# A change to a kernel

A Trainium2 kernel in Tile. Each change is traced through the code before it is run; then its result is given, and at the end why.

## The inputs

From the reference program:

~~~python
kernel_name = 'mk_xattn_ffn_d2_seqx_r4_9ff374'
~~~

The reference program's inputs, by name, type and shape:

~~~text
x: float32 [2, 512, 1024]
ctx_4096: float32 [2, 1024, 1024]
mask_BxSxS2_ff0: float32 [2, 512, 1024]
L0_xattn_x1_scale: float32 [1]
L0_xattn_x1_zp: float32 [1]
L0_xattn_x2_scale: float32 [1]
L0_xattn_x2_zp: float32 [1]
L0_ffn_W: float32 [1024, 1024]
L0_ffn_b: float32 [1024]
L0_ffn_A: float32 [8, 16, 1024]
L0_ffn_B: float32 [8, 1024, 16]
L0_ffn_router_W: float32 [8, 1024]
L0_ffn_router_b: float32 [8]
L1_xattn_wq: float32 [1024, 4096]
L1_xattn_wk: float32 [1024, 1024]
L1_xattn_wv: float32 [1024, 1024]
L1_xattn_wo: float32 [4096, 1024]
L1_ffn_W_up: float32 [1024, 1024]
L1_ffn_gate_w: float32 [4, 1024]
L1_ffn_expert_bias: float32 [4]
L1_ffn_lora_A: float32 [4, 8, 1024]
L1_ffn_lora_B: float32 [4, 1024, 8]
~~~

## The kernel

This version passes the check below.

~~~python
from contextlib import ExitStack
from itertools import chain
import numpy as np
import concourse.bass as bass
import concourse.tile as tile
from concourse import mybir
from concourse._compat import with_exitstack
from concourse.bass import ts
from concourse.masks import make_identity
F32 = mybir.dt.float32
BF16 = mybir.dt.bfloat16
AF = mybir.ActivationFunctionType
ALU = mybir.AluOpType
AX = mybir.AxisListType
P = 128
B, S, D = 2, 512, 1024
S2 = 1024
NH, NKV, DH = 32, 8, 128
GRP = NH // NKV
E0, R0 = 8, 16
E1, R1 = 4, 8
Q_START, Q_END = 179, S - 1
LORA_SCALING = 2.0
EPS = 1e-5
QMAX = 255.0
RND = 12582912.0
QMID = 128.0
NT = S // P
NC = D // P
NKT = S2 // P
HALF = 512
ATT_SCALE = float(np.float32(1.0) / np.sqrt(np.float32(DH)))
@with_exitstack
def decoder_kernel(
    ctx: ExitStack,
    tc: tile.TileContext,
    x_in: bass.AP,
    ctx_in: bass.AP,
    ctxT_in: bass.AP,
    maskT_in: bass.AP,
    qparams: dict,
    w0T: bass.AP,
    b0: bass.AP,
    a0T: bass.AP,
    bl0T: bass.AP,
    r0T: bass.AP,
    rb0: bass.AP,
    wq: bass.AP,
    wk: bass.AP,
    wv: bass.AP,
    wo: bass.AP,
    wupT: bass.AP,
    gaT: bass.AP,
    ebias: bass.AP,
    bl1T: bass.AP,
    cos_in: bass.AP,
    sin_in: bass.AP,
    out: bass.AP,
):
    nc = tc.nc
    const = ctx.enter_context(tc.tile_pool(name="const", bufs=1))
    sb = ctx.enter_context(tc.tile_pool(name="sb", bufs=1))
    ps = ctx.enter_context(tc.tile_pool(name="ps", bufs=2, space=bass.MemoryType.PSUM))
    dr = ctx.enter_context(tc.tile_pool(name="dr", bufs=1, space=bass.MemoryType.DRAM))
    n_tiles = [0]
    def new(shape, tag, bufs, dtype=F32):
        n_tiles[0] += 1
        return sb.tile(list(shape), dtype, tag=tag, name=f"{tag}_{n_tiles[0]}", bufs=bufs)
    def u8(shape, dtype=F32):
        return new(shape, "u8", 14, dtype)
    def u4(shape, dtype=F32):
        return new(shape, "u4", 17, dtype)
    def u2(shape, dtype=F32):
        return new(shape, "u2", 10, dtype)
    def small(shape):
        return new(shape, "small", 16)
    def ps_wide():
        n_tiles[0] += 1
        return ps.tile([P, D], F32, tag="wide", name=f"wide_{n_tiles[0]}", bufs=2)
    def ps_b(shape=(P, HALF), dtype=F32):
        n_tiles[0] += 1
        return ps.tile(list(shape), dtype, tag="b", name=f"b_{n_tiles[0]}", bufs=4)
    def ps_tr():
        return ps_b((P, 4, P))
    def spill(shape, name):
        return dr.tile(list(shape), F32, tag=name, name=name, bufs=1)
    ident = const.tile([P, P], F32, name="ident")
    make_identity(nc, ident)
    eps_t = const.tile([P, 1], F32, name="eps_t")
    nc.gpsimd.memset(eps_t, EPS)
    prefer = const.tile([P, E1], F32, name="prefer")
    for e in range(E1):
        nc.gpsimd.memset(prefer[:, e : e + 1], float(E1 - e))
    sel = const.tile([P, E0], F32, name="sel")
    nc.vector.tensor_reduce(sel, ident.rearrange("p (e r) -> p e r", r=R0), AX.X, ALU.add)
    qp = {}
    for name, ap in qparams.items():
        t = const.tile([P, 1], F32, name=f"qp_{name}")
        nc.gpsimd.dma_start(t, ap.partition_broadcast(P))
        qp[name] = t
    for side in ("x1", "x2"):
        t = const.tile([P, 1], F32, name=f"qp_inv_{side}")
        nc.vector.reciprocal(t, qp[f"{side}_scale"])
        qp[f"{side}_inv"] = t
    c_x1 = const.tile([P, 1], F32, name="c_x1")
    c_x2 = const.tile([P, 1], F32, name="c_x2")
    for c_t, side in ((c_x1, "x1"), (c_x2, "x2")):
        nc.vector.tensor_scalar(c_t, qp[f"{side}_zp"], -1.0, QMID, ALU.mult, ALU.add)
    kc2 = const.tile([P, 1], F32, name="kc2")
    nc.vector.tensor_scalar_mul(kc2, c_x2, float(D))
    s12 = const.tile([P, 1], F32, name="s12")
    nc.vector.tensor_tensor(s12, qp["x1_scale"], qp["x2_scale"], ALU.mult)
    ident_b = const.tile([P, P], BF16, name="ident_b")
    nc.vector.tensor_copy(ident_b, ident)
    ones_b = const.tile([P, P], BF16, name="ones_b")
    nc.vector.memset(ones_b, 1.0)
    rb_t = const.tile([P, E0], F32, name="rb_t")
    nc.gpsimd.dma_start(rb_t, rb0.partition_broadcast(P))
    eb_t = const.tile([P, E1], F32, name="eb_t")
    nc.gpsimd.dma_start(eb_t, ebias.partition_broadcast(P))
    r0_t = const.tile([P, NC, E0], F32, name="r0_t")
    nc.gpsimd.dma_start(r0_t, r0T.rearrange("(c p) e -> p c e", p=P))
    NGA = E1 + E1 * R1
    ga_t = const.tile([P, NC, NGA], F32, name="ga_t")
    nc.gpsimd.dma_start(ga_t, gaT.rearrange("(c p) e -> p c e", p=P))
    cos_t = [const.tile([P, HALF], F32, name="cos_t"), None]
    sin_t = [const.tile([P, HALF], F32, name="sin_t"), None]
    evac = [0]
    def copy_out(dst, src):
        evac[0] += 1
        if evac[0] % 2:
            nc.scalar.copy(dst, src)
        else:
            nc.vector.tensor_copy(dst, src)
    def moments(x_t, mv):
        stats = small([P, 2, 6])
        for i in range(2):
            nc.vector.bn_stats(stats[:, i, :], x_t[:, ts(i, HALF)])
        nc.vector.bn_aggr(mv, stats)
    def scaled(x_t, mean, rstd):
        h = u4([P, D])
        nc.vector.tensor_scalar(h, x_t, mean, rstd, ALU.subtract, ALU.mult)
        return h
    def layernorm(x_t):
        mv = small([P, 2])
        moments(x_t, mv)
        rstd = small([P, 1])
        nc.scalar.activation(rstd, mv[:, 1:2], AF.Sqrt, bias=eps_t)
        nc.vector.reciprocal(rstd, rstd)
        return scaled(x_t, mv[:, 0:1], rstd)
    def all_moments(b):
        mv, ready = small([P, NT, 2]), []
        for t in range(NT):
            moments(rows(b, t), mv[:, t, :])
            yield ready
        rstd = small([P, NT])
        nc.scalar.activation(rstd, mv[:, :, 1], AF.Sqrt, bias=eps_t)
        yield ready
        nc.vector.reciprocal(rstd, rstd)
        ready += [(mv[:, t, 0:1], rstd[:, t : t + 1]) for t in range(NT)]
        yield ready
    def quantized(dst, src, side):
        nc.vector.tensor_scalar(
            src, src, qp[f"{side}_inv"], qp[f"{side}_zp"], ALU.mult, ALU.add
        )
        nc.vector.tensor_scalar(src, src, 0.0, QMAX, ALU.max, ALU.min)
        nc.vector.tensor_scalar(dst, src, RND, RND + QMID, ALU.add, ALU.subtract)
    def transposed(src, dsts):
        tr = ps_wide().rearrange("p (i n) -> p i n", n=P)
        for i in range(NC):
            nc.tensor.transpose(tr[:, i, :], src[:, ts(i, P)], ident)
        nc.scalar.copy(dsts[0], tr[:, 0:4, :])
        nc.vector.tensor_copy(dsts[1], tr[:, 4:8, :])
    def rope(dst, acc, half, scale):
        for _ in rope_steps(dst, acc, half, scale):
            pass
    def rope_steps(dst, acc, half, scale):
        rot = u2([P, HALF])
        nc.scalar.activation(rot[0:64, :], acc[64:128, :], AF.Copy, scale=scale)
        nc.scalar.activation(rot[64:128, :], acc[0:64, :], AF.Copy, scale=scale)
        yield
        nc.vector.scalar_tensor_tensor(
            dst, acc, scale, cos_t[half], ALU.mult, ALU.mult
        )
        nc.vector.tensor_tensor(rot, rot, sin_t[half], ALU.mult)
        nc.vector.tensor_tensor(dst, dst, rot, ALU.add)
    def left_sums(eng, *args):
        return last_of(left_steps(eng, *args))
    def right_sums(eng, *args):
        return last_of(right_steps(eng, *args))
    def last_of(steps):
        for result in steps:
            pass
        return result
    def left_steps(eng, a11, a12, a21, a22, fresh):
        s1 = fresh()
        eng.tensor_tensor(s1, a21, a22, ALU.add)
        yield
        s2 = fresh()
        eng.tensor_tensor(s2, s1, a11, ALU.subtract)
        yield
        eng.tensor_tensor(a21, a11, a21, ALU.subtract)
        yield
        s4 = fresh()
        eng.tensor_tensor(s4, a12, s2, ALU.subtract)
        yield [a11, a12, s4, a22, s1, s2, a21]
    def right_steps(eng, b11, b12, b21, b22, fresh):
        t1 = fresh()
        eng.tensor_tensor(t1, b12, b11, ALU.subtract)
        yield
        t2 = fresh()
        eng.tensor_tensor(t2, b22, t1, ALU.subtract)
        yield
        eng.tensor_tensor(b12, b22, b12, ALU.subtract)
        yield
        t4 = fresh()
        eng.tensor_tensor(t4, b21, t2, ALU.subtract)
        yield [b11, b21, b22, t4, t1, t2, b12]
    def seven(product, emit):
        banks = {}
        for i in (1, 2, 6, 7, 5, 4, 3):
            first = {2: 1, 4: 7, 3: 5}.get(i, i)
            if i == first:
                banks[i] = ps_b()
            acc = banks[first]
            product(i, acc, i == first)
            if i == 1:
                u, c22, c21 = u2([P, HALF]), None, None
                nc.scalar.copy(u, acc)
            elif i == 2:
                emit(0, 0, acc)
            elif i == 6:
                nc.vector.tensor_tensor(u, u, acc, ALU.add)
            elif i == 7:
                c22 = u2([P, HALF])
                nc.vector.tensor_tensor(c22, u, acc, ALU.add)
            elif i == 5:
                nc.vector.tensor_tensor(c22, c22, acc, ALU.add)
                emit(1, 1, c22)
            elif i == 4:
                c21 = u2([P, HALF])
                nc.vector.tensor_tensor(c21, u, acc, ALU.add)
                emit(1, 0, c21)
            else:
                nc.vector.tensor_tensor(u, u, acc, ALU.add)
                emit(0, 1, u)
            yield
    def seven_onto(product, place, order=(1, 6, 2, 7, 5, 4, 3)):
        banks = {}
        for i in order:
            first = {2: 1, 4: 7, 3: 5}.get(i, i)
            if i == first:
                banks[i] = ps_b()
            acc = banks[first]
            product(i, acc, i == first)
            if i == 1:
                u = u2([P, HALF])
                nc.scalar.copy(u, acc)
            elif i == 6:
                nc.vector.tensor_tensor(u, u, acc, ALU.add)
            else:
                c = place(*{2: (0, 0), 7: (1, 1), 5: (1, 1), 4: (1, 0), 3: (0, 1)}[i])
                nc.vector.tensor_tensor(c, c, acc, ALU.add)
                if i != 2 and i != 7:
                    nc.gpsimd.tensor_tensor(c, c, u, ALU.add)
            yield
    def pair(a, b):
        for _ in range(2):
            next(a)
            yield
            next(b)
            yield
        yield from a
        yield from b
    def weave(main, side, every, skip=0):
        for i, _ in enumerate(main):
            if i >= skip and (i - skip) % every == 0:
                next(side, None)
    def advance(stretches, n):
        for _ in range(n):
            next(stretches)
    def accumulate(acc, pairs, start):
        for k, (lhsT, rhs) in enumerate(pairs):
            nc.tensor.matmul(
                acc,
                lhsT,
                rhs,
                start=start and k == 0,
                stop=k == len(pairs) - 1,
                skip_group_check=True,
            )
    def quad_weights(dram, q):
        raw = []
        for mh in range(2):
            for ch in range(2):
                w = u4([P, 4, 256])
                nc.sync.dma_start(w, dram[q, mh, ch])
                raw.append(w)
        return quad_sums(raw)
    def quad_sums(raw):
        return left_sums(nc.vector, *raw, lambda: u4([P, 4, 256]))
    x = [None] * B
    def rows(b, t):
        return x[b][t // 2][:, t % 2, :]
    def halves():
        return [u8([P, 2, D]) for _ in range(2)]
    kT_d = [[spill([P, S2], f"kT{b}_{g}") for g in range(NKV)] for b in range(B)]
    v_d = [[spill([P, NKT, 256], f"v{b}_{g}") for g in range(NKV // 2)] for b in range(B)]
    x_d = [[spill([P, 2, D], f"x{b}_{i}") for i in range(2)] for b in range(B)]
    q_d = [[spill([P, S], f"q{b}_{hd}") for hd in range(NH)] for b in range(B)]
    wo_d = [{i: spill([P, 2, HALF], f"wo{g}_{i}") for i in (4, 5, 6, 7)} for g in range(NKV)]
    def context_quarter(b, ch, kh, queue):
        t = u8([P, 4, HALF])
        queue.dma_start(
            t,
            ctxT_in[b, ts(ch, 4 * P), ts(kh, HALF)].rearrange("(c p) n -> p c n", p=P),
        )
        return t
    def context_sums(quarters):
        return right_sums(nc.vector, *quarters, lambda: u8([P, 4, HALF]))
    def quantized_product(b):
        x[b] = halves()
        for t in range(NT):
            nc.sync.dma_start(rows(b, t), x_in[b, ts(t, P), :])
        q2 = [u8([P, 4, D], BF16) for _ in range(2)]
        for k in range(NKT):
            c_t = u4([P, D])
            nc.sync.dma_start(c_t, ctx_in[b, ts(k, P), :])
            quantized(q2[k // 4][:, k % 4, :], c_t, "x2")
            if k % 2:
                yield
        x1T = u8([P, NC, S], BF16)
        rsum, l1s = [], []
        def turned(t):
            tr = ps_wide().bitcast(BF16)[:, 0 : NC * P].rearrange("p (c n) -> p c n", c=NC)
            for c in range(NC):
                nc.tensor.transpose(tr[:, c, :], l1s[t][:, ts(c, P)], ident_b)
            copy_out(x1T[:, :, ts(t, P)], tr)
        for t in range(NT):
            h = layernorm(rows(b, t))
            l1 = u2([P, D], BF16)
            quantized(l1, h, "x1")
            r = small([P, 1])
            nc.scalar.activation(h, l1, AF.Copy, accum_out=r)
            nc.vector.tensor_scalar(r, r, c_x2, None, ALU.mult)
            rsum.append(r)
            l1s.append(l1)
            if t > 1:
                turned(t - 2)
            yield
        turned(NT - 2)
        yield
        turned(NT - 1)
        cs = ps_wide()
        for n in range(2):
            for k in range(NKT):
                nc.tensor.matmul(
                    cs[:, ts(n, HALF)],
                    ones_b,
                    q2[k // 4][:, k % 4, ts(n, HALF)],
                    start=(k == 0),
                    stop=(k == NKT - 1),
                )
        csum = u4([P, D])
        nc.vector.tensor_scalar(csum, cs, kc2, c_x1, ALU.add, ALU.mult)
        yield
        for t in range(NT):
            acc = ps_wide()
            for n in range(2):
                for c in range(NC):
                    nc.tensor.matmul(
                        acc[:, ts(n, HALF)],
                        x1T[:, c, ts(t, P)],
                        q2[c // 4][:, c % 4, ts(n, HALF)],
                        start=(c == 0),
                        stop=(c == NC - 1),
                    )
            y = u4([P, D])
            nc.vector.scalar_tensor_tensor(y, acc, rsum[t], csum, ALU.add, ALU.add)
            xs = rows(b, t)
            nc.vector.scalar_tensor_tensor(xs, y, s12, xs, ALU.mult, ALU.add)
            yield
    def keys(b, q, ctx_ops, w):
        def group(m):
            def product(i, acc, start):
                accumulate(
                    acc,
                    [(w[i - 1][:, c, ts(m, P)], ctx_ops[i - 1][:, c, :]) for c in range(4)],
                    start,
                )
            def emit(i, j, src):
                dst = u2([P, HALF]) if (i, j) == (0, 0) else src
                rope(dst, src, j, 1.0)
                nc.sync.dma_start(kT_d[b][4 * q + 2 * i + m][:, ts(j, HALF)], dst)
            return seven(product, emit)
        return group(0), group(1)
    def values(b, q, ctx_ops, w):
        def blocks(kp):
            def product(i, acc, start):
                for n in range(2):
                    accumulate(
                        acc[:, ts(n, 256)],
                        [
                            (ctx_ops[i - 1][:, c, ts(2 * kp + n, P)], w[i - 1][:, c, :])
                            for c in range(4)
                        ],
                        start and n == 0,
                    )
            def emit(i, j, src):
                if (i, j) == (0, 0):
                    dst = u2([P, HALF])
                    nc.scalar.copy(dst, src)
                    src = dst
                nc.sync.dma_start(
                    v_d[b][2 * q + i][:, 4 * j + 2 * kp : 4 * j + 2 * kp + 2, :],
                    src.rearrange("p (k n) -> p k n", k=2),
                )
            return seven(product, emit)
        return blocks(0), blocks(1)
    def transposed_norm(b, places, ready=None):
        h = None
        for t in range(NT + 1):
            ahead = None
            if t < NT:
                ahead = scaled(rows(b, t), *ready[t]) if ready else layernorm(rows(b, t))
            if t:
                transposed(h, [places[j][t - 1] for j in range(2)])
            h = ahead
            yield
    def normed(b, tile, n, ready=None):
        if n == 2:
            hs = [tile([P, 4, S]) for _ in range(2)]
            quarters = [[hs[ch][:, :, ts(th, 256)] for ch in range(2)] for th in range(2)]
        else:
            quarters = [[tile([P, 4, 256]) for _ in range(2)] for _ in range(2)]
        steps = transposed_norm(
            b,
            [[quarters[t // 2][j][:, :, ts(t % 2, P)] for t in range(NT)] for j in range(2)],
            ready,
        )
        return quarters, steps
    def token_sums(quarters, fresh):
        return left_sums(
            nc.vector, quarters[0][0], quarters[0][1], quarters[1][0], quarters[1][1], fresh
        )
    def chunk(quarters, c, t):
        return quarters[t // 2][c // 4][:, c % 4, ts(t % 2, P)]
    def matrix(dram, tile, n):
        parts = []
        for i in range(4 // n):
            quarters = []
            for ch in range(2):
                for nh in range(2):
                    t = tile([P, n, HALF])
                    nc.sync.dma_start(
                        t,
                        dram[4 * P * ch + n * P * i : 4 * P * ch + n * P * (i + 1), ts(nh, HALF)].rearrange(
                            "(c p) n -> p c n", p=P
                        ),
                    )
                    quarters.append(t)
            parts.append(right_sums(nc.vector, *quarters, lambda: tile([P, n, HALF])))
        return lambda i, c: parts[c // n][i - 1][:, c % n, :]
    def linear(b, h_ops, w_ops, tT, bl):
        def blocks(s):
            lora = {2: (0, 0), 4: (1, 0), 5: (1, 1), 3: (2, 1)}
            def product(i, acc, start):
                pairs = [
                    (h_ops[i - 1][:, c, ts(s, P)], w_ops(i, c))
                    for c in range(4)
                ]
                if i in lora:
                    th, nh = lora[i]
                    pairs.append((tT()[th][:, ts(s, P)], bl[:, ts(nh, HALF)]))
                accumulate(acc, pairs, start)
            return seven_onto(
                product,
                lambda i, j: rows(b, 2 * i + s)[:, ts(j, HALF)],
                (1, 2, 6, 7, 5, 4, 3),
            )
        return pair(blocks(0), blocks(1))
    def split_tokens(tT, diff):
        nc.vector.tensor_tensor(diff, tT[:, 0:256], tT[:, 256:S], ALU.subtract)
        return tT[:, 0:256], tT[:, 256:S], diff
    def routed(b, quarters, a_t, b_t, result):
        for t in range(NT):
            nc.gpsimd.tensor_tensor(rows(b, t), rows(b, t), b_t, ALU.add)
        qm = small([P, 2, NC])
        for j in range(2):
            cs = slice(4 * j, 4 * j + 4)
            nc.vector.tensor_reduce(
                qm[:, 0, cs], quarters[0][j][:, :, Q_START:], AX.X, ALU.add
            )
            nc.vector.tensor_reduce(
                qm[:, 1, cs], quarters[1][j][:, :, : Q_END - 256], AX.X, ALU.add
            )
        nc.vector.tensor_tensor(qm[:, 0, :], qm[:, 0, :], qm[:, 1, :], ALU.add)
        nc.vector.tensor_scalar_mul(qm[:, 0, :], qm[:, 0, :], 1.0 / (Q_END - Q_START))
        yield
        yield
        racc = ps_b()
        for c in range(NC):
            nc.tensor.matmul(
                racc[:, :E0],
                qm[:, 0, c : c + 1].to_broadcast([P, P]),
                r0_t[:, c, :],
                start=(c == 0),
                stop=(c == NC - 1),
            )
        lg = small([P, E0])
        nc.vector.tensor_tensor(lg, racc[:, :E0], rb_t, ALU.add)
        nmx = small([P, 1])
        nc.vector.tensor_reduce(nmx, lg, AX.X, ALU.max, negate=True)
        ssum = small([P, 1])
        nc.scalar.activation(lg, lg, AF.Exp, bias=nmx, accum_out=ssum)
        nc.vector.reciprocal(ssum, ssum)
        nc.vector.tensor_tensor(lg, lg, sel, ALU.mult)
        rt = small([P, 1])
        nc.vector.tensor_reduce(rt, lg, AX.X, ALU.add)
        nc.vector.tensor_scalar(rt, rt, ssum, LORA_SCALING, ALU.mult, ALU.mult)
        yield
        yield
        yield
        tacc = ps_b()
        for th in range(2):
            for c in range(NC):
                nc.tensor.matmul(
                    tacc[:, ts(th, 256)],
                    a_t[:, c, :],
                    quarters[th][c // 4][:, c % 4, :],
                    start=(c == 0),
                    stop=(c == NC - 1),
                )
        tT, diff = u2([P, S]), u2([P, 256])
        nc.vector.tensor_scalar(tT, tacc, rt, None, ALU.mult)
        result[b] = split_tokens(tT, diff)
        yield
    def queries(q, h_ops, w, later=None):
        def head(m):
            def product(i, acc, start):
                accumulate(
                    acc,
                    [(w[i - 1][:, c, ts(m, P)], h_ops[i - 1][:, c, :]) for c in range(4)],
                    start,
                )
            def finish(i, j, src):
                dst = u2([P, HALF]) if (i, j) == (0, 0) else src
                yield from rope_steps(dst, src, 0, ATT_SCALE)
                nc.sync.dma_start(q_d[j][4 * q + 2 * i + m], dst)
            def emit(i, j, src):
                steps = finish(i, j, src)
                next(steps)
                if later is None:
                    next(steps, None)
                else:
                    later.append(steps)
            return seven(product, emit)
        return head(0), head(1)
    def output_sums(g):
        raw = []
        for kh in range(2):
            t = u8([P, 2, 2, HALF])
            nc.sync.dma_start(
                t,
                wo[ts(2 * g + kh, 2 * P), :].rearrange("(i p) (j n) -> p j i n", p=P, j=2),
            )
            raw.append(t)
        sums = u8([P, 2, 2, HALF])
        places = iter([sums[:, 0], sums[:, 1], raw[1][:, 0]])
        ops = right_sums(
            nc.vector, raw[0][:, 0], raw[0][:, 1], raw[1][:, 0], raw[1][:, 1], lambda: next(places)
        )
        for i in (4, 5, 6, 7):
            nc.sync.dma_start(wo_d[g][i], ops[i - 1])
    def output_operand(g, i):
        t = u4([P, 2, HALF])
        if i < 4:
            kh, nh = {1: (0, 0), 2: (1, 0), 3: (1, 1)}[i]
            nc.sync.dma_start(
                t,
                wo[ts(2 * g + kh, 2 * P), ts(nh, HALF)].rearrange("(i p) n -> p i n", p=P),
            )
        else:
            nc.sync.dma_start(t, wo_d[g][i])
        return t
    def over_partitions(src, op, negate=False):
        src = src.rearrange("p (q t) -> p t q", t=NT)
        tr = ps_wide()[:, 0:HALF].rearrange("p (t q) -> p t q", t=NT)
        for t in range(NT):
            nc.tensor.transpose(tr[:, t, :], src[:, t, :], ident)
        r = small([P, NT])
        nc.vector.tensor_reduce(r, tr, AX.X, op, negate=negate)
        return r
    def to_row(col):
        n_tiles[0] += 1
        row = dr.tile([S], F32, tag="row", name=f"row_{n_tiles[0]}", bufs=8)
        nc.scalar.dma_start(row.rearrange("(p t) -> p t", t=NT), col)
        return row
    def from_row(row):
        t = u2([P, S])
        nc.scalar.dma_start(t, row.partition_broadcast(P))
        return t
    mask = [None] * 4
    class Head:
        def __init__(self, n, kv, oT):
            self.b, self.hd = n // NH, n % NH
            self.kT, self.v = kv
            self.oT = oT
            self.qT = u2([P, S])
            nc.sync.dma_start(self.qT, q_d[self.b][self.hd])
            self.e = []
        def scores(self, j):
            if j % 2 == 0:
                self.e.append(u8([P, 4, S]))
            sc = ps_wide()
            for n in range(2):
                nc.tensor.matmul(
                    sc[:, ts(n, HALF)],
                    self.kT[:, ts(2 * j + n, P)],
                    self.qT,
                    start=True,
                    stop=True,
                )
            if self.hd == 0:
                mask[j] = u4([P, 2, S])
                nc.sync.dma_start(
                    mask[j],
                    maskT_in[self.b, ts(j, 2 * P), :].rearrange("(k p) q -> p k q", p=P),
                )
            js = slice(2 * (j % 2), 2 * (j % 2) + 2)
            nc.vector.tensor_tensor(
                self.e[j // 2][:, js, :], sc.rearrange("p (k q) -> p k q", k=2), mask[j], ALU.add
            )
        def tree(self):
            e = self.e
            m = self.m = u4([P, 2, S])
            nc.vector.tensor_tensor(m, e[0][:, 0:2, :], e[0][:, 2:4, :], ALU.max)
            yield
            nc.vector.tensor_tensor(m, m, e[1][:, 0:2, :], ALU.max)
            yield
            nc.vector.tensor_tensor(m, m, e[1][:, 2:4, :], ALU.max)
            yield
            nc.vector.tensor_tensor(m[:, 0, :], m[:, 0, :], m[:, 1, :], ALU.max)
            yield
        def turn_maximum(self):
            self.nmx = over_partitions(self.m[:, 0, :], ALU.max, True)
            self.nmx = to_row(self.nmx)
        def turn_sum(self):
            den = over_partitions(self.d[:, 0, :], ALU.add)
            nc.vector.reciprocal(den, den)
            self.den = to_row(den)
        def place_maximum(self):
            self.nmf = ps_b()
            nc.scalar.copy(self.nmf, self.nmx)
        def exponential(self, j):
            e = self.e[j]
            nc.vector.tensor_tensor(
                e, e, self.nmf.unsqueeze(1).to_broadcast([P, 4, S]), ALU.add
            )
            nc.scalar.activation(e, e, AF.Exp)
            if j == 0:
                d = self.d = u4([P, 2, S])
                nc.gpsimd.tensor_tensor(d, e[:, 0:2, :], e[:, 2:4, :], ALU.add)
            else:
                d = self.d
                nc.gpsimd.tensor_tensor(d, d, e[:, 0:2, :], ALU.add)
                nc.gpsimd.tensor_tensor(d, d, e[:, 2:4, :], ALU.add)
                nc.gpsimd.tensor_tensor(d[:, 0, :], d[:, 0, :], d[:, 1, :], ALU.add)
        def attend(self, j):
            if j == 0:
                self.acc = ps_b()
            for k in range(4 * j, 4 * j + 4):
                nc.tensor.matmul(
                    self.acc,
                    self.v[:, k, :],
                    self.e[j][:, k % 4, :],
                    start=(k == 0),
                    stop=(k == NKT - 1),
                )
            if j:
                nc.scalar.copy(self.oT, self.acc)
        def normalize(self):
            nc.gpsimd.tensor_tensor(self.oT, self.oT, self.den, ALU.mult)
    def projection(b, o_ops, w_ops):
        for s in range(2):
            def product(i, acc, start):
                accumulate(
                    acc,
                    [(o_ops[i - 1][:, h, ts(s, P)], w_ops[i][:, h, :]) for h in range(2)],
                    start,
                )
            yield from seven_onto(product, lambda i, j: rows(b, 2 * i + s)[:, ts(j, HALF)])
    def attention(extra):
        total = B * NH
        heads, outs, kv = {}, {}, {}
        stretches = iter(())
        def begin(n):
            if n >= total:
                return
            gg = n // GRP
            if gg not in kv:
                b, g = gg // NKV, gg % NKV
                kT = u4([P, S2])
                nc.sync.dma_start(kT, kT_d[b][g])
                v = u4([P, NKT, DH])
                nc.sync.dma_start(v, v_d[b][g // 2][:, :, ts(g % 2, DH)])
                kv[gg] = kT, v
                outs[gg] = u8([P, GRP, S])
            heads[n] = Head(n, kv[gg], outs[gg][:, n % GRP, :])
        begin(0)
        for n in range(-2, total + GRP + 1):
            new, mid, old = heads.get(n + 2), heads.get(n + 1), heads.get(n)
            begin(n + 3)
            if new:
                for j in range(4):
                    new.scores(j)
            yield
            if n - 1 in heads:
                heads.pop(n - 1).normalize()
            if n == GRP - 1 or n == NH:
                x[n // NH] = halves()
                for t, d in zip(x[n // NH], x_d[n // NH]):
                    nc.sync.dma_start(t, d)
            if GRP <= n <= total and n % GRP == 0:
                oT = outs.pop(n // GRP - 1)
                sums = u8([P, 3, 2, 256])
                places = iter(range(3))
                o_ops = left_sums(
                    nc.gpsimd,
                    oT[:, 0:2, 0:256],
                    oT[:, 2:4, 0:256],
                    oT[:, 0:2, 256:S],
                    oT[:, 2:4, 256:S],
                    lambda: sums[:, next(places)],
                )
                following = n // GRP - 1, o_ops
            tree = new.tree() if new else iter(())
            k = (n - 1) % GRP
            if n > GRP and k == 0:
                gg, o_ops = following
                stretches = projection(gg // NKV, o_ops, dict(w_ops))
            for _ in range(3 + k % 2):
                next(stretches, None)
                next(tree, None)
            if n > GRP and gg + 1 < B * NKV:
                for i in {2: (1, 6, 2), 3: (7, 5, 4, 3)}.get(k, ()):
                    w_ops[i] = output_operand((gg + 1) % NKV, i)
            for _ in range(extra.pop(n, 0)):
                next(extra["products"])
                next(tree, None)
            if n == GRP:
                w_ops = {i: output_operand(0, i) for i in (1, 6, 2, 7, 5, 4, 3)}
            for steps in (tree, *extra["later"]):
                for _ in steps:
                    pass
            extra["later"].clear()
            yield
            if mid:
                mid.place_maximum()
            if old:
                old.turn_sum()
                old.attend(0)
            if mid:
                mid.exponential(0)
            if old:
                old.den = from_row(old.den)
            if new:
                new.turn_maximum()
            if mid:
                mid.exponential(1)
            if new:
                new.nmx = from_row(new.nmx)
            if old:
                old.attend(1)
            yield
    def gated(quarters):
        zT, diff = u2([P, S]), u2([P, 256])
        gaccs = []
        for t in range(NT):
            if t % 2 == 0:
                gacc2 = ps_b((P, 2, 256))
            gacc = gacc2[:, t % 2]
            for c in range(NC):
                nc.tensor.matmul(
                    gacc[:, :NGA],
                    chunk(quarters, c, t),
                    ga_t[:, c, :],
                    start=(c == 0),
                    stop=(c == NC - 1),
                )
            gaccs.append(gacc)
        zs = []
        for t, gacc in enumerate(gaccs):
            lg = small([P, E1])
            nc.vector.tensor_tensor(lg, gacc[:, :E1], eb_t, ALU.add)
            mx = small([P, 1])
            nc.vector.tensor_reduce(mx, lg, AX.X, ALU.max)
            nc.vector.tensor_scalar(lg, lg, mx, None, ALU.is_equal)
            nc.vector.tensor_tensor(lg, lg, prefer, ALU.mult)
            nc.vector.tensor_reduce(mx, lg, AX.X, ALU.max)
            nc.vector.tensor_scalar(lg, lg, mx, None, ALU.is_equal)
            if t % 2 == 0:
                z2 = u2([P, 2, P])
                nc.gpsimd.memset(z2, 0.0)
            z = z2[:, t % 2]
            nc.vector.tensor_tensor(
                z[:, : E1 * R1].rearrange("p (e r) -> p e r", r=R1),
                gacc[:, E1:NGA].rearrange("p (e r) -> p e r", r=R1),
                lg.unsqueeze(2).to_broadcast([P, E1, R1]),
                ALU.mult,
            )
            zs.append(z)
        yield
        tr = ps_tr()
        for t, z in enumerate(zs):
            nc.tensor.transpose(tr[:, t, :], z, ident)
        nc.vector.tensor_copy(zT, tr.rearrange("p t n -> p (t n)"))
        yield split_tokens(zT, diff)
    ctx.enter_context(tc.manual_schedule(engines={mybir.EngineType.PE}))
    wk_raw = [[u4([P, 4, 256]) for _ in range(4)] for _ in range(2)]
    ctx_raw = [u8([P, 4, HALF]) for _ in range(4)]
    def load_weight(q, mh, ch):
        nc.sync.dma_start(wk_raw[q][2 * mh + ch], wk[q, mh, ch])
    def load_context(queue, ch, kh, cs):
        queue.dma_start(
            ctx_raw[2 * ch + kh][:, cs, :],
            ctxT_in[0, ts(ch, 4 * P), ts(kh, HALF)].rearrange("(c p) n -> p c n", p=P)[:, cs, :],
        )
    for c in range(4):
        cs = slice(c, c + 1)
        nc.sync.dma_start(wk_raw[0][0][:, cs, :], wk[0, 0, 0][:, cs, :])
        load_context(nc.scalar, 0, 0, cs)
    load_weight(0, 0, 1)
    load_context(nc.scalar, 1, 0, slice(0, 2))
    load_context(nc.sync, 1, 0, slice(2, 4))
    load_weight(1, 0, 0)
    load_weight(1, 0, 1)
    nc.sync.dma_start(cos_t[0], cos_in[:, 0:HALF])
    nc.sync.dma_start(sin_t[0], sin_in[:, 0:HALF])
    for ch in range(2):
        load_weight(0, 1, ch)
        load_context(nc.sync, ch, 1, slice(0, 4))
    late = u4([P, 2, HALF])
    nc.sync.dma_start(late[:, 0, :], cos_in[:, HALF:S2])
    nc.sync.dma_start(late[:, 1, :], sin_in[:, HALF:S2])
    cos_t[1], sin_t[1] = late[:, 0, :], late[:, 1, :]
    for ch in range(2):
        load_weight(1, 1, ch)
    ctx_ops = [ctx_raw[0], ctx_raw[2]] + [None] * 5
    w = [wk_raw[q][0:2] + [None] * 5 for q in range(2)]
    first = [keys(0, q, ctx_ops, w[q]) for q in range(2)]
    with tc.manual_schedule(engines={mybir.EngineType.DVE}):
        rights = right_steps(nc.vector, *ctx_raw, lambda: u8([P, 4, HALF]))
        lefts = left_steps(nc.vector, *wk_raw[0], lambda: u4([P, 4, 256]))
        advance(rights, 2)
        advance(lefts, 2)
        for g in first[0]:
            next(g)
        next(first[0][0])
        next(rights)
        next(lefts)
        next(first[0][1])
        w[0][:] = next(lefts)
        ctx_ops[:] = next(rights)
        for _ in range(2):
            for g in first[1]:
                next(g)
    w[1][:] = quad_sums(wk_raw[1])
    side = chain(quantized_product(0), quantized_product(1))
    for b in range(B):
        if b == 1:
            ctx_raw = [context_quarter(1, ch, kh, nc.scalar) for ch in range(2) for kh in range(2)]
            w = quad_weights(wk, 0)
            ctx_ops = context_sums(ctx_raw)
        for i, stage in enumerate((keys, keys, values, values)):
            if b == 0 and i < 2:
                main = chain(*first[i])
            else:
                main = pair(*stage(b, i % 2, ctx_ops, w))
            weave(main, side, 2, 8 if b == 0 and i == 0 else 0)
            if i < 3 and (b, i) != (0, 0):
                w = quad_weights((wk, wv)[(i + 1) // 2], (i + 1) % 2)
            if i == 1 and b == 1:
                for _ in side:
                    pass
                ab_t = u8([P, 2, D])
                a_t, b_t = ab_t[:, 0].rearrange("p (c m) -> p c m", c=NC), ab_t[:, 1]
                nc.sync.dma_start(a_t, a0T.rearrange("(c p) m -> p c m", p=P))
                nc.gpsimd.dma_start(b_t, b0.partition_broadcast(P))
                tT = [None] * B
                hs, steps = normed(0, u8, 2)
                side = chain(steps, routed(0, hs, a_t, b_t, tT))
    for _ in side:
        pass
    def eights():
        places = (t[:, 2 * i : 2 * i + 2, :] for t in (u8([P, 4, S]), u8([P, 4, S])) for i in range(2))
        return lambda: next(places).rearrange("p c (i n) -> p (c i) n", i=2)
    hb = [[], []]
    def query_norm(b):
        hb[b] = [u8([P, 4, S]) for _ in range(2)]
        return transposed_norm(
            b, [[hb[b][j][:, :, ts(t, P)] for t in range(NT)] for j in range(2)]
        )
    bl_t = u8([P, D])
    nc.sync.dma_start(bl_t, bl0T)
    w_ops = matrix(w0T, u4, 2)
    for b in range(B):
        main = linear(b, token_sums(hs, eights()), w_ops, lambda: tT[b], bl_t)
        if b == 0:
            hs, steps = normed(1, u8, 2)
            side = chain(steps, routed(1, hs, a_t, b_t, tT))
        else:
            side = query_norm(0)
        weave(main, side, 1 + b, 3)
        for _ in side:
            pass
    def put_away(b):
        for t, d in zip(x[b], x_d[b]):
            nc.sync.dma_start(d, t)
    put_away(0)
    w = [quad_weights(wq, 0), quad_weights(wq, 1)]
    side = query_norm(1)
    h_ops = [hb[0][0], hb[0][1]] + [None] * 5
    early = [head for q in range(2) for head in queries(q, h_ops, w[q])]
    for _ in range(2):
        for head in early:
            next(head)
            next(side, None)
    put_away(1)
    h_ops[:] = right_sums(
        nc.vector, hb[0][0], hb[1][0], hb[0][1], hb[1][1], lambda: u8([P, 4, HALF])
    )
    later = []
    for q in range(NH // 4):
        heads = (
            early[2 * q : 2 * q + 2]
            if q < 2
            else queries(q, h_ops, w, later if q == NH // 4 - 1 else None)
        )
        main = chain(*heads) if q < 2 else pair(*heads)
        for g in ((0,), (1,), (2,), (3,), (4,), (5,), (6, 7), ())[q]:
            output_sums(g)
        if q < NH // 4 - 1:
            for _ in main:
                pass
            if q > 0:
                w = quad_weights(wq, q + 1)
    extra = {-2: 3, -1: 2, 0: 2, 1: 2, 2: 2, 3: 2, 4: 1}
    steps = attention({**extra, "products": main, "later": later})
    with tc.manual_schedule(
        engines={
            mybir.EngineType.DVE,
            mybir.EngineType.Activation,
            mybir.EngineType.Pool,
        }
    ):
        for _ in range(3 * (B * NH - 5)):
            next(steps)
        stats = all_moments(0)
        for _ in range(NT):
            for _ in range(2):
                next(steps)
            ready = next(stats)
            next(steps)
        next(steps)
        next(stats)
        next(steps)
        next(stats)
        hs, norms = normed(0, u8, 2, ready)
        next(norms)
        next(steps)
    for _ in range(2):
        next(steps)
        for _ in range(2):
            next(steps)
            next(norms)
    gates = gated(hs)
    next(gates)
    for _ in range(2):
        next(steps)
    zTs = [next(gates), None]
    bl_t = u4([P, D])
    nc.sync.dma_start(bl_t, bl1T)
    w_ops = matrix(wupT, u8, 4)
    main = linear(0, token_sums(hs, lambda: u4([P, 4, 256])), w_ops, lambda: zTs[0], bl_t)
    advance(main, 4)
    for _ in range(3):
        next(steps)
    advance(main, 3)
    for _ in steps:
        pass
    hs, norms = normed(1, u4, 4)
    weave(main, norms, 1, 2)
    for _ in norms:
        pass
    for t in range(NT):
        nc.sync.dma_start(out[0, ts(t, P), :], rows(0, t))
    gates = gated(hs)
    next(gates)
    main = linear(1, token_sums(hs, lambda: u4([P, 4, 256])), w_ops, lambda: zTs[1], bl_t)
    advance(main, 2)
    zTs[1] = next(gates)
    for _ in main:
        pass
    for t in range(NT):
        nc.sync.dma_start(out[1, ts(t, P), :], rows(1, t))
def rope_tables():
    inv = (1.0 / np.float32(10000.0) ** (np.arange(0, DH, 2, dtype=np.float32) / DH)).astype(
        np.float32
    )
    ang = np.arange(S2, dtype=np.float32)[None, :] * inv[:, None]
    cos, sin = np.cos(ang), np.sin(ang)
    return (
        np.ascontiguousarray(np.concatenate([cos, cos]), np.float32),
        np.ascontiguousarray(np.concatenate([-sin, sin]), np.float32),
    )
def kernel(**inputs):
    import concourse.bacc as bacc
    from concourse.bass_utils import run_bass_kernel_spmd
    a = {k: np.asarray(v) for k, v in inputs.items()}
    cos, sin = rope_tables()
    lora1 = np.zeros((P, D), np.float32)
    lora1[: E1 * R1] = a["L1_ffn_lora_B"].transpose(0, 2, 1).reshape(E1 * R1, D)
    def by_quad(w):
        n = w.shape[1] // HALF
        return w.reshape(2, 4, P, n, 2, HALF // 2).transpose(3, 4, 0, 2, 1, 5)
    given = {
        "x_in": a["x"],
        "ctx_in": a["ctx_4096"],
        "ctxT_in": a["ctx_4096"].transpose(0, 2, 1),
        "maskT_in": a["mask_BxSxS2_ff0"].transpose(0, 2, 1),
        "x1_scale": a["L0_xattn_x1_scale"],
        "x1_zp": a["L0_xattn_x1_zp"],
        "x2_scale": a["L0_xattn_x2_scale"],
        "x2_zp": a["L0_xattn_x2_zp"],
        "w0T": a["L0_ffn_W"].T,
        "b0": a["L0_ffn_b"],
        "a0T": a["L0_ffn_A"].reshape(E0 * R0, D).T,
        "bl0T": a["L0_ffn_B"].transpose(0, 2, 1).reshape(E0 * R0, D),
        "r0T": a["L0_ffn_router_W"].T,
        "rb0": a["L0_ffn_router_b"],
        "wq": by_quad(a["L1_xattn_wq"]),
        "wk": by_quad(a["L1_xattn_wk"]),
        "wv": by_quad(a["L1_xattn_wv"]),
        "wo": a["L1_xattn_wo"],
        "wupT": a["L1_ffn_W_up"].T,
        "gaT": np.concatenate(
            [a["L1_ffn_gate_w"].T, a["L1_ffn_lora_A"].reshape(E1 * R1, D).T], axis=1
        ),
        "ebias": a["L1_ffn_expert_bias"],
        "bl1T": lora1,
        "cos_in": cos,
        "sin_in": sin,
    }
    nc = bacc.Bacc("TRN2", target_bir_lowering=False, num_devices=1)
    arrays, aps = {}, {}
    for name, arr in given.items():
        arr = np.ascontiguousarray(arr)
        arrays[f"in_{name}_dram"] = arr
        aps[name] = nc.dram_tensor(
            f"in_{name}_dram", arr.shape, mybir.dt.from_np(arr.dtype), kind="ExternalInput"
        ).ap()
    qparams = {k: aps.pop(k) for k in ("x1_scale", "x1_zp", "x2_scale", "x2_zp")}
    y = nc.dram_tensor("out_0_dram", (B, S, D), F32, kind="ExternalOutput").ap()
    with tile.TileContext(nc) as tc:
        decoder_kernel(tc, qparams=qparams, out=y, **aps)
    r = run_bass_kernel_spmd(nc, [arrays], core_ids=[0])
    return r.results[0]["out_0_dram"]
~~~

## The check

Each version is built for the chip and then run in the instruction-level simulator with its race detector on. The run must end, and the outputs must be finite and agree with the reference within bounds. A version can fail by a data race, a semaphore race, a deadlock, NaN or inf, wrong values, a read of memory that it has not written, or a refusal by the build. The simulator fills memory that was never written with NaN and refuses most reads of bytes that still belong to an earlier tile. Tile gives a tile its slot at its first write; tiles of one tag take their slots in the order in which the code first writes them, while other ready work may be reordered; a deadlock over slots is found when the kernel is built. The race detector takes semaphore waits and drains, with what follows from them, as order. Queue order serves between TensorE's matmuls and transposes, except in the row-tile case below; on another engine it does not order a compute instruction's write after an earlier compute instruction's read, whatever the distance. It also counts as data races, when nothing orders them, two engines on one PSUM bank and 32-partition quadrant, reads included; two matmuls from different row tiles of one tiling mode into one bank and quadrant; and two Pool instructions in which different Q7 cores both read or both write the same 16 partitions, the cores being counted from each operand's start partition. A wait on an engine's compute instruction covers its earlier compute instructions. Most reads of SBUF or PSUM bytes last written under another tensor's name are refused, padding included.

## Change 1, to the kernel above

~~~diff
--- before.py
+++ after.py
@@ -694,6 +694,10 @@
         total = B * NH
         heads, outs, kv = {}, {}, {}
         stretches = iter(())
+        def rotate():
+            for rotation in extra["later"]:
+                next(rotation, None)
+            extra["later"].clear()
         def begin(n):
             if n >= total:
                 return
@@ -739,58 +743,59 @@
             if n > GRP and k == 0:
                 gg, o_ops = following
                 stretches = projection(gg // NKV, o_ops, dict(w_ops))
-            for _ in range(3 + k % 2):
+            for _ in range(3 + k % 2 if n > GRP else 0):
                 next(stretches, None)
                 next(tree, None)
             if n > GRP and gg + 1 < B * NKV:
                 for i in {2: (1, 6, 2), 3: (7, 5, 4, 3)}.get(k, ()):
                     w_ops[i] = output_operand((gg + 1) % NKV, i)
             for _ in range(extra.pop(n, 0)):
+                for _ in range(2):
+                    next(tree, None)
                 next(extra["products"])
-                next(tree, None)
             if n == GRP:
                 w_ops = {i: output_operand(0, i) for i in (1, 6, 2, 7, 5, 4, 3)}
-            for steps in (tree, *extra["later"]):
-                for _ in steps:
-                    pass
-            extra["later"].clear()
+            for _ in tree:
+                pass
             yield
             if mid:
                 mid.place_maximum()
             if old:
                 old.turn_sum()
+                rotate()
                 old.attend(0)
+            elif new:
+                new.turn_maximum()
             if mid:
                 mid.exponential(0)
             if old:
                 old.den = from_row(old.den)
-            if new:
-                new.turn_maximum()
+                if new:
+                    new.turn_maximum()
             if mid:
                 mid.exponential(1)
             if new:
                 new.nmx = from_row(new.nmx)
             if old:
                 old.attend(1)
+            rotate()
             yield
     def gated(quarters):
         zT, diff = u2([P, S]), u2([P, 256])
-        gaccs = []
+        gaccs = ps_wide().rearrange("p (t n) -> p t n", t=NT)
         for t in range(NT):
-            if t % 2 == 0:
-                gacc2 = ps_b((P, 2, 256))
-            gacc = gacc2[:, t % 2]
             for c in range(NC):
                 nc.tensor.matmul(
-                    gacc[:, :NGA],
+                    gaccs[:, t, :NGA],
                     chunk(quarters, c, t),
                     ga_t[:, c, :],
                     start=(c == 0),
                     stop=(c == NC - 1),
                 )
-            gaccs.append(gacc)
+            yield
         zs = []
-        for t, gacc in enumerate(gaccs):
+        for t in range(NT):
+            gacc = gaccs[:, t, :]
             lg = small([P, E1])
             nc.vector.tensor_tensor(lg, gacc[:, :E1], eb_t, ALU.add)
             mx = small([P, 1])
@@ -947,6 +952,56 @@
                 w = quad_weights(wq, q + 1)
     extra = {-2: 3, -1: 2, 0: 2, 1: 2, 2: 2, 3: 2, 4: 1}
     steps = attention({**extra, "products": main, "later": later})
+    stats = all_moments(0)
+    last = {"zT": [None] * B, "w": [None] * 7, "h": [None] * 7}
+    def turn_away():
+        last["ready"] = next(stats)
+        put_away(0)
+        hs = [u8([P, 4, S]) for _ in range(2)]
+        last["hs"] = [[hs[ch][:, :, ts(th, 256)] for ch in range(2)] for th in range(2)]
+    def fetch_half(i):
+        last["rows"] = u8([P, 2, D])
+        nc.sync.dma_start(last["rows"], x_d[0][i])
+    def scale_row(t):
+        mean, rstd = last["ready"][t]
+        r = last["rows"][:, t % 2, :]
+        nc.vector.tensor_scalar(r, r, mean, rstd, ALU.subtract, ALU.mult)
+    def turn_row(t):
+        transposed(
+            last["rows"][:, t % 2, :],
+            [last["hs"][t // 2][j][:, :, ts(t % 2, P)] for j in range(2)],
+        )
+    def fetch_weight(i, ch, nh):
+        t = last["w"][i - 1] = u8([P, 4, HALF])
+        nc.sync.dma_start(
+            t,
+            wupT[ts(ch, 4 * P), ts(nh, HALF)].rearrange("(c p) n -> p c n", p=P),
+        )
+    def fetch_rows():
+        x[0] = halves()
+        for t, d in zip(x[0], x_d[0]):
+            nc.sync.dma_start(t, d)
+    def begin_map():
+        hs = last["hs"]
+        last["h"][:2] = hs[0]
+        last["gates"] = gated(hs)
+    hooks = {(42, 0): [lambda: next(stats)], (42, 1): [turn_away]}
+    for t in range(NT):
+        hooks[(38 + t, 1)] = [lambda: next(stats)]
+    for i in range(2):
+        n = 44 + 4 * i
+        hooks[(n, 2)] = [lambda i=i: fetch_half(i)]
+        hooks[(n + 1, 1)] = [lambda i=i: scale_row(2 * i)]
+        hooks[(n + 2, 1)] = [lambda i=i: turn_row(2 * i), lambda i=i: scale_row(2 * i + 1)]
+        hooks[(n + 3, 1)] = [lambda i=i: turn_row(2 * i + 1)]
+    hooks[(60, 2)] = [lambda: fetch_weight(1, 0, 0), lambda: fetch_weight(2, 1, 0)]
+    hooks[(61, 2)] = [fetch_rows, begin_map]
+    hooks[(62, 1)] = [lambda: advance(last["gates"], 4)]
+    hooks[(62, 2)] = [
+        lambda: next(last["gates"]),
+        lambda: fetch_weight(7, 0, 1),
+        lambda: fetch_weight(3, 1, 1),
+    ]
     with tc.manual_schedule(
         engines={
             mybir.EngineType.DVE,
@@ -954,49 +1009,49 @@
             mybir.EngineType.Pool,
         }
     ):
-        for _ in range(3 * (B * NH - 5)):
+        for i in range(3 * (B * NH + 2)):
             next(steps)
-        stats = all_moments(0)
-        for _ in range(NT):
-            for _ in range(2):
-                next(steps)
-            ready = next(stats)
-            next(steps)
-        next(steps)
-        next(stats)
-        next(steps)
-        next(stats)
-        hs, norms = normed(0, u8, 2, ready)
-        next(norms)
-        next(steps)
+            n, phase = divmod(i, 3)
+            for act in hooks.get((n - 2, phase), ()):
+                act()
+            if (n - 2, phase) == (63, 1):
+                zTs = [next(last["gates"]), None]
+                h_ops, parts = last["h"], last["w"]
+                w_ops = lambda i, c: parts[i - 1][:, c, :]
+                bl_t = u4([P, D])
+                nc.sync.dma_start(bl_t, bl1T)
+                main = linear(0, h_ops, w_ops, lambda: zTs[0], bl_t)
+                advance(main, 2)
+    h_ops[:] = token_sums(last["hs"], lambda: u4([P, 4, 256]))
     for _ in range(2):
         next(steps)
-        for _ in range(2):
-            next(steps)
-            next(norms)
-    gates = gated(hs)
-    next(gates)
-    for _ in range(2):
-        next(steps)
-    zTs = [next(gates), None]
-    bl_t = u4([P, D])
-    nc.sync.dma_start(bl_t, bl1T)
-    w_ops = matrix(wupT, u8, 4)
-    main = linear(0, token_sums(hs, lambda: u4([P, 4, 256])), w_ops, lambda: zTs[0], bl_t)
-    advance(main, 4)
-    for _ in range(3):
-        next(steps)
-    advance(main, 3)
+    parts[:] = right_sums(
+        nc.vector, parts[0], parts[6], parts[1], parts[2], lambda: u8([P, 4, HALF])
+    )
+    advance(main, 5)
     for _ in steps:
         pass
     hs, norms = normed(1, u4, 4)
-    weave(main, norms, 1, 2)
-    for _ in norms:
+    gates = gated(hs)
+    def turned_and_gated():
+        next(norms)
+        yield
+        next(norms)
+        yield
+        for _ in range(3):
+            next(norms)
+            next(gates)
+            yield
+        next(gates)
+        yield
+        next(gates)
+        yield
+    side = turned_and_gated()
+    weave(main, side, 1)
+    for _ in side:
         pass
     for t in range(NT):
         nc.sync.dma_start(out[0, ts(t, P), :], rows(0, t))
-    gates = gated(hs)
-    next(gates)
     main = linear(1, token_sums(hs, lambda: u4([P, 4, 256])), w_ops, lambda: zTs[1], bl_t)
     advance(main, 2)
     zTs[1] = next(gates)
~~~

### Trace

1. The diff, hunk by hunk.
- `rotate()` is new. It advances the generators in `extra["later"]` once each and clears the list (u2 tiles, `q_d`).
- The main loop skips `stretches` for `n <= GRP`, advances the tree before `products`, drains the tree alone, and moves `turn_maximum` and `rotate` in phase 2.
- `gated` puts `gaccs` in one `wide` PSUM tile (2 banks) instead of two `b` tiles, and yields after each `t`.
- `last` and `hooks` are new. Batch 0 goes to `x_d[0]`, is fetched back by halves into a u8 tile, scaled, transposed into two u8 tiles, and fetched again as `x[0]`. Four u8 weight tiles come by `fetch_weight`.
- The manual loop now runs to n = 63 and starts `linear(0)` inside it. The tail gets `turned_and_gated`.

2. Does `rotate` finish each query rotation? `emit` takes one `next`, which issues the two ACT copies. `rope_steps` has one `yield`, so a second `next` runs the DVE part and the `q_d` store, then ends. The products run at n = -2..4. Heads of the last quad start at `begin(28)`, at n = 25. The stores are long traced by then, so this is sound.

3. Do the tree steps survive? `tree` has four yields, and `for _ in tree: pass` exhausts whatever is left. `self.m` is complete before `turn_maximum` in phase 2. In that phase `turn_maximum` runs exactly once: either in the `elif new` branch or under `if old: if new`. It precedes `new.nmx = from_row(new.nmx)` in both.

4. Hook indices: `divmod(i, 3)` with `n - 2` gives the attention's n. i = 0 gives (-2, 0), and i = 197 gives (63, 2). Each hook runs after that phase's yield.
Is `x[0]` final at `all_moments`? The projection of gg = 7 starts at n = 33 and takes 3+4+3+4 = 14 stretches, ending at n = 36. The statistics run at n = 38..41, the Sqrt at (42, 0), and the reciprocal and `ready` at (42, 1). `put_away(0)` follows, and the halves are read at (44, 2) and (48, 2) through the same DRAM tile. Data order is sound.

5. `gated` in `wide`: [P, 4, 256] in F32 is 4 KiB, with t = 0, 1 in the first bank and t = 2, 3 in the second. Per the Trainium skill's PSUM page, `first_mm` clears the written-bits of the bank, not its data. The group of t = 0 has ended before t = 1 starts, so its sums stay. DVE reads come after all four groups in the code, each with a dependency on the groups of its bank. In the tail, `transposed` rotates through the other `wide` slot. The gate for row 0 comes after transposes 0 and 1, and the one for row 3 after transpose 3. This holds.

6. Operands of the early `linear(0)`: the order is (1, 2, 6, 7, 5, 4, 3) and `pair` alternates blocks, so `advance(main, 2)` uses only product 1, with `h_ops[0] = hs[0][0]` and `parts[0]`. The `None` entries are filled by `h_ops[:]` and `parts[:]` before `advance(main, 5)`. `right_sums` receives b11 = parts[0], b12 = parts[6], b21 = parts[1] and b22 = parts[2], matching `fetch_weight(1, 2, 7, 3)`. Correct.

7. Now the u8 slots; `new(shape, "u8", 14, dtype)` gives 14. Lifetimes in the attention:
- each head has two `e` tiles, from its `scores` to its `attend(1)` two trips later;
- `oT` of group gg is first written by `nc.scalar.copy(self.oT, self.acc)` at n = 4gg, phase 2, and lives until the projection ends at n = 4gg + 8;
- `sums` is written at n = 4gg + 4 and lives to n = 4gg + 8.
Check against the old code at n = 36, phase 1: x[0] and x[1] 4, e 6, oT 2, sums 2, total 14. The tag is exactly full there, which agrees with a passing kernel.

8. A middle trip of the new code. After (44, 2): e of heads 45 and 46 take 4, x[1] 2, `hs` 2 at most (written from (46, 1)), oT10, oT11 and sums10 take 3, sum 11. `fetch_half` makes 12. At n = 45 and 46 `scores` brings at most 14. The rows tile ends at (47, 1). At n = 48, phase 1, the new `sums` gives 6+2+2+2+2 = 14. It fits.

9. The trip at n = 60. After phase 2, head 60's `e` is released; heads 61 and 62 hold 4. x[1] holds 2 and `hs` 2, since `gated` reads it only at (62, 1). oT14 and sums14 serve the projection of n = 61..64, and oT15 was first written in this phase: 3. Sum 11. Then `hooks[(60, 2)]` calls `fetch_weight(1, 0, 0)` and `fetch_weight(2, 1, 0)`, each `u8([P, 4, HALF])`: 13. These weights are read only at (63, 1) and later.

10. n = 61, phase 0: `new = heads.get(63)`, so `scores(0)` takes slot 14 for e[0], and `scores(2)` asks for a fifteenth for e[1]. Can anything be released first? The earliest candidate is head 61's e[0], after `old.attend(0)` in phase 2 of n = 61; the oT14 group and x[1] last longer.
Could the later weights be placed after e[1] instead? No: tiles of one tag are first written in code order, and the weight DMAs come first.

11. Does the wait cycle? DVE is manually scheduled, so the mask add of `scores(2)` stands at its head, with everything later behind it. PE is manual too: `scores(2)` and `scores(3)` fill both `wide` slots, which only those DVE adds can drain. PE then reaches the projection, whose sums need DVE, and after it `turn_sum`, whose `over_partitions` needs a `wide` slot. `attend(0)` stands behind that. So e[1] waits for `attend`, `attend` for the `wide` slot and the projection's DVE work, and those for the DVE add that waits for e[1]. This is a closed cycle.

12. Remaining places. At (61, 2) `fetch_rows` would raise the count to 15 as well, but no `scores` follows at n = 62, so only a sync DMA would wait until head 62's `e` ends. The same holds for (62, 2) with head 63. Those would be delays rather than cycles. `hs` quarters overwritten by `token_sums` come after the gate matmuls.

13. Weighing: data flow, banks and operands close. The u8 count of 15 against 14 at n = 61 is met on every schedule, since PE and DVE orders are fixed by the code there. The forecast is a slot deadlock, to be reported while the kernel is built.

Verdict before the run: it deadlocks (chance of passing: 10 in 100).

### Result

The version deadlocked.

~~~text
DeadlockException: Deadlock detected!
Tile u8_2280_9761 (needed by I-9765, InstTensorTensor from kernel.py::631) is waiting for a slot of tag 'u8' of pool 'sb' (bufs=14); all of that tag's slots are held by u8_1561_7055, u8_1562_7056, u8_1817_8014, u8_1818_8015, u8_2083_9028, u8_2180_9390, u8_2225_9562, u8_2228_9571, u8_2250_9650, u8_2253_9659, u8_2256_9669, u8_2275_9748, u8_2276_9750, u8_2277_9752.
Tile wide_2288_9790 (needed by I-9791, InstMatmult from kernel.py::590) is waiting for a slot of tag 'wide' of pool 'ps' (bufs=2); all of that tag's slots are held by wide_2281_9762, wide_2282_9766.
If the tiles on a line above must be live at the same time, raise bufs= for their tag or give some of them another tag.
  line 1120, in kernel: with tile.TileContext(nc) as tc:
~~~

## Trying a fix

Steps 9 to 11 found this: `u8_2280`, the `e[1]` of head 63 at line 631, meets 14 held slots, among them `u8_2275` and `u8_2276`, the weights of `hooks[(60, 2)]`; `wide_2281` and `wide_2282` close the cycle. Both weights must follow head 63's scores.

~~~diff
--- before.py
+++ after.py
@@ -995,6 +995,10 @@
         hooks[(n + 2, 1)] = [lambda i=i: turn_row(2 * i), lambda i=i: scale_row(2 * i + 1)]
         hooks[(n + 3, 1)] = [lambda i=i: turn_row(2 * i + 1)]
-    hooks[(60, 2)] = [lambda: fetch_weight(1, 0, 0), lambda: fetch_weight(2, 1, 0)]
-    hooks[(61, 2)] = [fetch_rows, begin_map]
+    hooks[(61, 2)] = [
+        lambda: fetch_weight(1, 0, 0),
+        lambda: fetch_weight(2, 1, 0),
+        fetch_rows,
+        begin_map,
+    ]
     hooks[(62, 1)] = [lambda: advance(last["gates"], 4)]
     hooks[(62, 2)] = [
~~~

Head 63's scores then reach 13 `u8` tiles. Head 61's release leaves 11; weights make 13, and the second row half waits for head 62. Later, `w3` waits for head 63, and `sums` at n = 64 makes 14. The last tile of `right_sums` waits for the final projection, which PE runs before product 4 needs it; DVE is free by then. The risk is the unseen tail's `u2`, `u4` or PSUM order. Chance of passing: 82 in 100.

The patched version passed the check.

The run confirms that the patched order leaves no slot deadlock and passes the check; its slot counts were not printed, and the patched version was not run on a chip. The patch cures the fault, giving up the two fetches' earlier start. "Both weights must follow head 63's scores" is false: 11 tiles, one weight and two `e` tiles make 14, so moving only `fetch_weight(2, 1, 0)` would also meet the count.

## Why change 1 failed

The rule is the check's: tiles of one tag are first written in code order, so a prefetch written earlier keeps its slot while a later tile waits. A wait closes into a cycle when the releasing instruction stands behind it in the fixed PE and DVE orders. Before the change, `matrix(wupT, u8, 4)` followed all the score calls, so no weight held a slot that a head's `e` needed.

On a chip. The build stops while the instructions are being ordered, so no program exists and nothing reaches a chip.

The trace in hindsight. The forecast was right, and by the right cause; steps 9 to 11 decided it.

One link in step 11 is false: it has PE wait for "the projection's DVE work". The three products traced at n = 61 are 1, 6 and 2, and product 2 reuses the bank of product 1 after an ACT copy. The wait for a `wide` slot is the one that the message shows, and it suffices.

Step 12's excess of 15 at (61, 2) and (62, 2) remains in the patched version, whose pass bears out that it is a delay and not a cycle.

To carry over. When a change prefetches into a tag inside a manually ordered loop, count the live tiles at each later allocation from that tag while the prefetched tiles are live. Where the count exceeds the slots, see whether the freeing instruction stands, directly or through other waits, behind the one that waits.
